# First raw-Bass version of the full DLRM tower: table gathers, pairwise dot products per sample, pair packing and a three-layer MLP over four 128-sample tiles

A Trainium2 kernel in raw Bass, reviewed for correctness before it was run.

## The reference

~~~python
import numpy as np
import jax
import jax.numpy as jnp
def _softmax(x, axis=-1):
    return jax.nn.softmax(x, axis=axis)
def _gelu(x):
    return jax.nn.gelu(x, approximate=True)
def _silu(x):
    return jax.nn.silu(x)
def _sigmoid(x):
    return jax.nn.sigmoid(x)
def _layernorm(x, axis=-1, eps=1e-05):
    m = jnp.mean(x, axis=axis, keepdims=True)
    v = jnp.var(x, axis=axis, keepdims=True)
    return (x - m) / jnp.sqrt(v + eps)
def _scatter_add(tgt, idx, src, axis=0):
    return tgt.at[idx].add(src)
def _segment_sum(src, seg, n):
    return jax.ops.segment_sum(src, seg, n)
kernel_name = 'mk_dlrm_tower_d1_rec_r8_4fa472'
def setup_inputs(seed: int=0):
    np.random.seed(seed)
    _w = jnp.asarray
    def _rec_inputs():
        import jax
        import jax.numpy as jnp
        _tk = jax.random.key(seed)
        ids = jnp.stack([jax.random.randint(jax.random.fold_in(_tk, 200 + f), (512,), 0, v, jnp.int32) for f, v in enumerate([125000, 12500, 1000, 1250, 12500, 12500, 1250, 12500, 1250, 1000, 1000, 1000, 1000, 1000, 1000, 1250, 1000, 12500, 1250, 1000, 12500, 1000, 1250, 1000, 12500, 1000])], axis=1)
        tbl_0 = 0.05 * jax.random.normal(jax.random.fold_in(_tk, 500 + 0), (125000, 128), jnp.float32)
        tbl_1 = 0.05 * jax.random.normal(jax.random.fold_in(_tk, 500 + 1), (12500, 128), jnp.float32)
        tbl_2 = 0.05 * jax.random.normal(jax.random.fold_in(_tk, 500 + 2), (1000, 128), jnp.float32)
        tbl_3 = 0.05 * jax.random.normal(jax.random.fold_in(_tk, 500 + 3), (1250, 128), jnp.float32)
        tbl_4 = 0.05 * jax.random.normal(jax.random.fold_in(_tk, 500 + 4), (12500, 128), jnp.float32)
        tbl_5 = 0.05 * jax.random.normal(jax.random.fold_in(_tk, 500 + 5), (12500, 128), jnp.float32)
        tbl_6 = 0.05 * jax.random.normal(jax.random.fold_in(_tk, 500 + 6), (1250, 128), jnp.float32)
        tbl_7 = 0.05 * jax.random.normal(jax.random.fold_in(_tk, 500 + 7), (12500, 128), jnp.float32)
        tbl_8 = 0.05 * jax.random.normal(jax.random.fold_in(_tk, 500 + 8), (1250, 128), jnp.float32)
        tbl_9 = 0.05 * jax.random.normal(jax.random.fold_in(_tk, 500 + 9), (1000, 128), jnp.float32)
        tbl_10 = 0.05 * jax.random.normal(jax.random.fold_in(_tk, 500 + 10), (1000, 128), jnp.float32)
        tbl_11 = 0.05 * jax.random.normal(jax.random.fold_in(_tk, 500 + 11), (1000, 128), jnp.float32)
        tbl_12 = 0.05 * jax.random.normal(jax.random.fold_in(_tk, 500 + 12), (1000, 128), jnp.float32)
        tbl_13 = 0.05 * jax.random.normal(jax.random.fold_in(_tk, 500 + 13), (1000, 128), jnp.float32)
        tbl_14 = 0.05 * jax.random.normal(jax.random.fold_in(_tk, 500 + 14), (1000, 128), jnp.float32)
        tbl_15 = 0.05 * jax.random.normal(jax.random.fold_in(_tk, 500 + 15), (1250, 128), jnp.float32)
        tbl_16 = 0.05 * jax.random.normal(jax.random.fold_in(_tk, 500 + 16), (1000, 128), jnp.float32)
        tbl_17 = 0.05 * jax.random.normal(jax.random.fold_in(_tk, 500 + 17), (12500, 128), jnp.float32)
        tbl_18 = 0.05 * jax.random.normal(jax.random.fold_in(_tk, 500 + 18), (1250, 128), jnp.float32)
        tbl_19 = 0.05 * jax.random.normal(jax.random.fold_in(_tk, 500 + 19), (1000, 128), jnp.float32)
        tbl_20 = 0.05 * jax.random.normal(jax.random.fold_in(_tk, 500 + 20), (12500, 128), jnp.float32)
        tbl_21 = 0.05 * jax.random.normal(jax.random.fold_in(_tk, 500 + 21), (1000, 128), jnp.float32)
        tbl_22 = 0.05 * jax.random.normal(jax.random.fold_in(_tk, 500 + 22), (1250, 128), jnp.float32)
        tbl_23 = 0.05 * jax.random.normal(jax.random.fold_in(_tk, 500 + 23), (1000, 128), jnp.float32)
        tbl_24 = 0.05 * jax.random.normal(jax.random.fold_in(_tk, 500 + 24), (12500, 128), jnp.float32)
        tbl_25 = 0.05 * jax.random.normal(jax.random.fold_in(_tk, 500 + 25), (1000, 128), jnp.float32)
        _rk = jax.random.fold_in(_tk, 7)
        r_dense = -0.000520686 + 1.00062 * jax.random.normal(jax.random.fold_in(_rk, 101), (512, 128), jnp.float32)
        W_top1 = 0.0456912 * jax.random.normal(jax.random.fold_in(_tk, 801), (479, 512), jnp.float32)
        W_top2 = 0.0441942 * jax.random.normal(jax.random.fold_in(_tk, 802), (512, 256), jnp.float32)
        W_top3 = 0.0625 * jax.random.normal(jax.random.fold_in(_tk, 803), (256, 1), jnp.float32)
        b_top1 = jnp.zeros((512,), jnp.float32)
        b_top2 = jnp.zeros((256,), jnp.float32)
        return (r_dense, ids, tbl_0, tbl_1, tbl_2, tbl_3, tbl_4, tbl_5, tbl_6, tbl_7, tbl_8, tbl_9, tbl_10, tbl_11, tbl_12, tbl_13, tbl_14, tbl_15, tbl_16, tbl_17, tbl_18, tbl_19, tbl_20, tbl_21, tbl_22, tbl_23, tbl_24, tbl_25, W_top1, b_top1, W_top2, b_top2, W_top3)
    r_dense, ids, tbl_0, tbl_1, tbl_2, tbl_3, tbl_4, tbl_5, tbl_6, tbl_7, tbl_8, tbl_9, tbl_10, tbl_11, tbl_12, tbl_13, tbl_14, tbl_15, tbl_16, tbl_17, tbl_18, tbl_19, tbl_20, tbl_21, tbl_22, tbl_23, tbl_24, tbl_25, W_top1, b_top1, W_top2, b_top2, W_top3 = _rec_inputs()
    def _L0_rec_setup():
        import jax, jax.numpy as jnp
        import numpy as np
        B, NUM_EMBS, D = (2048, 26, 128)
        key = jax.random.key(seed)
        k1, k2 = jax.random.split(key)
        dense = jax.random.normal(k1, (B, D), dtype=jnp.float32)
        embs = jax.random.normal(k2, (B, NUM_EMBS, D), dtype=jnp.float32)
        return {'dense': dense, 'embs': embs}
    _L0_rec_all = _L0_rec_setup()
    _L0_rec_in = {k: v for k, v in _L0_rec_all.items() if k in ()}
    del _L0_rec_all
    return {'r_dense': r_dense, 'ids': ids, 'tbl_0': tbl_0, 'tbl_1': tbl_1, 'tbl_2': tbl_2, 'tbl_3': tbl_3, 'tbl_4': tbl_4, 'tbl_5': tbl_5, 'tbl_6': tbl_6, 'tbl_7': tbl_7, 'tbl_8': tbl_8, 'tbl_9': tbl_9, 'tbl_10': tbl_10, 'tbl_11': tbl_11, 'tbl_12': tbl_12, 'tbl_13': tbl_13, 'tbl_14': tbl_14, 'tbl_15': tbl_15, 'tbl_16': tbl_16, 'tbl_17': tbl_17, 'tbl_18': tbl_18, 'tbl_19': tbl_19, 'tbl_20': tbl_20, 'tbl_21': tbl_21, 'tbl_22': tbl_22, 'tbl_23': tbl_23, 'tbl_24': tbl_24, 'tbl_25': tbl_25, 'W_top1': W_top1, 'b_top1': b_top1, 'W_top2': W_top2, 'b_top2': b_top2, 'W_top3': W_top3}
def reference(r_dense, ids, tbl_0, tbl_1, tbl_2, tbl_3, tbl_4, tbl_5, tbl_6, tbl_7, tbl_8, tbl_9, tbl_10, tbl_11, tbl_12, tbl_13, tbl_14, tbl_15, tbl_16, tbl_17, tbl_18, tbl_19, tbl_20, tbl_21, tbl_22, tbl_23, tbl_24, tbl_25, W_top1, b_top1, W_top2, b_top2, W_top3):
    import jax
    import jax.numpy as jnp
    def _L0_rec_ref(dense, embs):
        import jax, jax.numpy as jnp
        import numpy as np
        B, NUM_EMBS, D = (2048, 26, 128)
        T = jnp.concatenate([dense[:, None, :], embs], axis=1)
        N = T.shape[1]
        Z = jnp.einsum('bnd,bmd->bnm', T, T)
        iu0, iu1 = jnp.triu_indices(N, k=1)
        return Z[:, iu0, iu1]
    e = jnp.stack([tbl_0[ids[:, 0]], tbl_1[ids[:, 1]], tbl_2[ids[:, 2]], tbl_3[ids[:, 3]], tbl_4[ids[:, 4]], tbl_5[ids[:, 5]], tbl_6[ids[:, 6]], tbl_7[ids[:, 7]], tbl_8[ids[:, 8]], tbl_9[ids[:, 9]], tbl_10[ids[:, 10]], tbl_11[ids[:, 11]], tbl_12[ids[:, 12]], tbl_13[ids[:, 13]], tbl_14[ids[:, 14]], tbl_15[ids[:, 15]], tbl_16[ids[:, 16]], tbl_17[ids[:, 17]], tbl_18[ids[:, 18]], tbl_19[ids[:, 19]], tbl_20[ids[:, 20]], tbl_21[ids[:, 21]], tbl_22[ids[:, 22]], tbl_23[ids[:, 23]], tbl_24[ids[:, 24]], tbl_25[ids[:, 25]]], axis=1)
    z = _L0_rec_ref(r_dense, e)
    z = z.reshape(z.shape[0], -1)
    h = jnp.concatenate([z, r_dense], axis=1)
    h = jnp.maximum(h @ W_top1 + b_top1, 0.0)
    h = jnp.maximum(h @ W_top2 + b_top2, 0.0)
    y = h @ W_top3
    return y
_drawn_inputs = setup_inputs
def setup_inputs(seed=0):
    import zlib
    import numpy as np
    out = dict(_drawn_inputs(seed))
    spreads = {'b_top1': (0.0, 0.1), 'b_top2': (0.0, 0.1)}
    factors = {}
    for name, (base, spread) in spreads.items():
        noise = np.random.default_rng([zlib.crc32(name.encode()), seed]).standard_normal(out[name].shape)
        drawn = base * np.exp(spread * noise) if base else spread * noise
        out[name] = jnp.asarray(drawn.astype(out[name].dtype))
    for name, factor in factors.items():
        out[name] = (out[name] * factor).astype(out[name].dtype)
    return out
~~~

## The kernel

A first version; none has passed the check yet.

The kernel gathers 26 embedding rows per sample by indirect DMA, transposes them on TensorE and forms the pairwise products of four samples per matmul. It keeps the diagonal blocks, turns them sample-major with 32x32 VectorE transposes and packs the upper triangle with eight rectangle copies whose order is baked into a permuted `W_top1`. The MLP then runs feature-major with its epilogues split between ScalarE and VectorE. All ordering is by hand-written semaphores, with the eight PSUM banks double-buffered by role.

~~~python
import concourse.bass as bass
from concourse import mybir
from contextlib import ExitStack
P = 128
BATCH = 512
TILES = BATCH // P
TABLES = 26
ITEMS = TABLES + 1
SLOT = 32
QUADS = P // SLOT
GROUPS = P // QUADS
ITEM_GROUP = 4
ITEM_GROUPS = -(-ITEMS // ITEM_GROUP)
PARTNERS = ITEMS - 1
GROUPS_PER_BANK = 4
GRAM_BANKS = 2
GRAM_STEPS = GROUPS // (GROUPS_PER_BANK * GRAM_BANKS)
PAIR_COLS = 378
PAIR_CHUNKS = 3
PAIR_K = PAIR_COLS // PAIR_CHUNKS
H1, H2 = 512, 256
H1_CHUNKS, H2_CHUNKS = H1 // P, H2 // P
H1_HALF = H1_CHUNKS // 2
def pair_rectangles():
    return [
        (1, 28, 14, 0, 14, 14),
        (2, 14, 7, 0, 7, 7),
        (4, 7, 3, 0, 4, 3),
        (4, 7, 1, 0, 1, 1),
        (4, 7, 2, 0, 1, 2),
        (4, 7, 5, 3, 2, 2),
        (4, 7, 4, 3, 1, 1),
        (4, 7, 6, 5, 1, 1),
    ]
def pair_order():
    return [
        (g * apart + n0 + n, g * apart + m0 + m)
        for repeats, apart, m0, n0, ms, ns in pair_rectangles()
        for g in range(repeats)
        for m in range(ms)
        for n in range(ns)
    ]
def dlrm_tower(nc, ids, dense, tables, w1_pairs, w1_dense, w2, small, out):
    f32 = mybir.dt.float32
    u32 = mybir.dt.uint32
    ALU = mybir.AluOpType
    ACT = mybir.ActivationFunctionType
    with ExitStack() as ctx:
        def sb(name, shape, dt=f32):
            return ctx.enter_context(nc.sbuf_tensor(name, shape, dt))
        def ps(name, shape):
            return ctx.enter_context(nc.psum_tensor(name, shape, f32))
        def sem(name):
            return ctx.enter_context(nc.semaphore(name))
        index = sb("index", [P, TILES, TABLES], u32)
        rows = sb("rows", [P, TILES, ITEMS, P])
        ident = sb("ident", [P, P])
        items_t = sb("items_t", [P, TILES, GROUPS, QUADS, SLOT])
        dense_t = sb("dense_t", [P, P])
        pair_by_n = sb("pair_by_n", [P, 2, ITEMS, GROUPS])
        pair_by_b = sb("pair_by_b", [P, 36 * SLOT])
        pairs = sb("pairs", [P, PAIR_COLS])
        pairs_t = sb("pairs_t", [PAIR_K, PAIR_CHUNKS, P])
        h1_t = sb("h1_t", [P, H1_CHUNKS, P])
        h2_t = sb("h2_t", [P, H2_CHUNKS, P])
        y = sb("y", [P, TILES])
        w1p = sb("w1p", [PAIR_K, PAIR_CHUNKS, H1])
        w1d = sb("w1d", [P, H1])
        w2s = sb("w2s", [P, H1_CHUNKS, H2])
        smalls = sb("smalls", [P, H1_CHUNKS + 2 * H2_CHUNKS])
        b1 = smalls[:, 0:H1_CHUNKS]
        b2 = smalls[:, H1_CHUNKS:H1_CHUNKS + H2_CHUNKS]
        w3 = smalls[:, H1_CHUNKS + H2_CHUNKS:H1_CHUNKS + 2 * H2_CHUNKS]
        turned = [ps(f"turned{i}", [P, ITEM_GROUP, P]) for i in range(2)]
        gram = [ps(f"gram{i}", [P, GRAM_BANKS, 512]) for i in range(2)]
        mlp = [ps(f"mlp{i}", [P, 4, P]) for i in range(2)]
        ids_in = sem("ids_in")
        dense_in = sem("dense_in")
        w1_in = sem("w1_in")
        w2_in = sem("w2_in")
        small_in = sem("small_in")
        rows_in = [[sem(f"rows_in{t}_{q}") for q in range(ITEM_GROUPS)] for t in range(TILES)]
        ident_zero = sem("ident_zero")
        ident_done = sem("ident_done")
        pads_done = sem("pads_done")
        block_turned = sem("block_turned")
        block_moved = [sem("block_moved_dve"), sem("block_moved_act")]
        gram_done = sem("gram_done")
        gram_moved_dve = sem("gram_moved_dve")
        gram_moved_act = sem("gram_moved_act")
        pairs_by_sample = sem("pairs_by_sample")
        pairs_packed = sem("pairs_packed")
        h1_done = sem("h1_done")
        h1_moved = [sem("h1_moved_act"), sem("h1_moved_dve")]
        h2_done = sem("h2_done")
        h2_moved = [sem("h2_moved_act"), sem("h2_moved_dve")]
        y_done = sem("y_done")
        y_moved = sem("y_moved")
        out_done = sem("out_done")
        def group_items(q):
            return range(ITEM_GROUP * q, min(ITEM_GROUP * (q + 1), ITEMS))
        BLOCKS = ITEM_GROUPS + 1
        def block_bank(t, q):
            return (BLOCKS * t + q) % 2, (BLOCKS * t + q) // 2
        block = ctx.enter_context(nc.Block())
        @block.sync
        def _(sp):
            sp.dma_start(index[:, :, :], ids.rearrange("(p t) f -> p t f", t=TILES).bitcast(u32)).then_inc(ids_in, 16)
            sp.dma_start(rows[:, :, 0, :], dense.rearrange("(p t) d -> p t d", t=TILES)).then_inc(dense_in, 16)
            sp.dma_start(w1p[:, :, :], w1_pairs.rearrange("(c k) n -> k c n", k=PAIR_K)).then_inc(w1_in, 16)
            sp.dma_start(w1d[:, :], w1_dense).then_inc(w1_in, 16)
            sp.dma_start(w2s[:, :, :], w2.rearrange("(c k) n -> k c n", k=P)).then_inc(w2_in, 16)
            sp.dma_start(smalls[:, :], small).then_inc(small_in, 16)
            sp.wait_ge(y_moved, TILES)
            sp.dma_start(out.rearrange("(p t) o -> p (t o)", t=TILES), y[:, :]).then_inc(out_done, 16)
            sp.wait_ge(out_done, 16)
        @block.gpsimd
        def _(pool):
            nc.gpsimd.memset(ident[:, :], 0.0).then_inc(ident_zero, 1)
            pool.wait_ge(ident_zero, 1)
            nc.gpsimd.affine_select(out=ident[:, :], in_=ident[:, :], compare_op=ALU.not_equal, fill=1.0, base=0,
                                    pattern=[[-1, P]], channel_multiplier=1).then_inc(ident_done, 1)
            pool.wait_ge(ids_in, 16)
            for t in range(TILES):
                for q in range(ITEM_GROUPS):
                    for i in group_items(q):
                        if i == 0:
                            continue
                        pool.indirect_dma_start(
                            rows[:, t, i, :], None, tables[i - 1][:, :],
                            bass.IndirectOffsetOnAxis(ap=index[:, t, i - 1:i], axis=0),
                        ).then_inc(rows_in[t][q], 16)
        @block.tensor
        def _(pe):
            pe.wait_ge(ident_done, 1)
            pe.wait_ge(dense_in, 16)
            for t in range(TILES):
                for q in range(ITEM_GROUPS):
                    gathered = len([i for i in group_items(q) if i > 0])
                    bank, before = block_bank(t, q)
                    pe.wait_ge(rows_in[t][q], 16 * gathered)
                    if before:
                        pe.wait_ge(block_moved[bank], before)
                    for k, i in enumerate(group_items(q)):
                        last = nc.tensor.transpose(turned[bank][:, k, :], rows[:, t, i, :], ident[:, :])
                    last.then_inc(block_turned, 1)
                for parity in range(2):
                    bank, before = block_bank(t, ITEM_GROUPS - 1 - parity)
                    pe.wait_ge(block_moved[bank], before + 1)
                pe.wait_ge(pads_done, 1)
                for s in range(GRAM_STEPS):
                    step = GRAM_STEPS * t + s
                    if step >= 2:
                        pe.wait_ge(gram_moved_dve, step - 1)
                        pe.wait_ge(gram_moved_act, step - 1)
                    for bank in range(GRAM_BANKS):
                        for k in range(GROUPS_PER_BANK):
                            group = (s * GRAM_BANKS + bank) * GROUPS_PER_BANK + k
                            samples = items_t[:, t, group, :, :]
                            cols = QUADS * PARTNERS
                            last = nc.tensor.matmul(gram[step % 2][:, bank, cols * k:cols * (k + 1)],
                                                    samples.rearrange("d j i -> d (j i)"), samples[:, :, 1:ITEMS], start=True, stop=True)
                    last.then_inc(gram_done, 1)
                bank, before = block_bank(t, ITEM_GROUPS)
                pe.wait_ge(block_moved[bank], before)
                pe.wait_ge(pairs_packed, t + 1)
                for c in range(PAIR_CHUNKS):
                    last = nc.tensor.transpose(turned[bank][0:PAIR_K, c, :], pairs[:, PAIR_K * c:PAIR_K * (c + 1)], ident[:, :])
                last.then_inc(block_turned, 1)
                if t == 0:
                    pe.wait_ge(w1_in, 32)
                for j in range(H1_CHUNKS):
                    cols = slice(P * j, P * (j + 1))
                    side, k = j // H1_HALF, j % H1_HALF
                    if t > 0 and k == 0:
                        pe.wait_ge(*[(h2_moved[0], t), (y_moved, t)][side])
                    nc.tensor.matmul(mlp[side][:, k, :], w1d[:, cols], dense_t[:, :], start=True, stop=False)
                    if j == 0:
                        pe.wait_ge(block_moved[bank], before + 1)
                    for c in range(PAIR_CHUNKS):
                        last = nc.tensor.matmul(mlp[side][:, k, :], w1p[:, c, cols], pairs_t[:, c, :],
                                                start=False, stop=(c == PAIR_CHUNKS - 1))
                    if k == H1_HALF - 1:
                        last.then_inc(h1_done, 1)
                if t == 0:
                    pe.wait_ge(w2_in, 16)
                pe.wait_ge(h1_moved[0], H1_HALF * (t + 1))
                for j in range(H2_CHUNKS):
                    for c in range(H1_CHUNKS):
                        if j == 0 and c >= H1_HALF:
                            pe.wait_ge(h1_moved[1], H1_HALF * t + c - H1_HALF + 1)
                        last = nc.tensor.matmul(mlp[j][:, 0, :], w2s[:, c, P * j:P * (j + 1)], h1_t[:, c, :],
                                                start=(c == 0), stop=(c == H1_CHUNKS - 1))
                    last.then_inc(h2_done, 1)
                pe.wait_ge(small_in, 16)
                pe.wait_ge(h2_moved[0], t + 1)
                pe.wait_ge(h2_moved[1], t + 1)
                for c in range(H2_CHUNKS):
                    last = nc.tensor.matmul(mlp[1][:, 1, 0:1], h2_t[:, c, :], w3[:, c:c + 1],
                                            start=(c == 0), stop=(c == H2_CHUNKS - 1))
                last.then_inc(y_done, 1)
        def item_view(t, q):
            lo, hi = group_items(q)[0], group_items(q)[-1] + 1
            return items_t[:, t, :, :, lo:hi].rearrange("d g j i -> d i j g")
        def turned_view(t, q):
            bank, _ = block_bank(t, q)
            return turned[bank][:, 0:len(group_items(q)), :].rearrange("d i (j g) -> d i j g", j=QUADS)
        def gram_views(t, s, j):
            cols = QUADS * PARTNERS
            part = slice(SLOT * j, SLOT * (j + 1))
            src = gram[(GRAM_STEPS * t + s) % 2][part, :, 0:GROUPS_PER_BANK * cols]
            src = src.rearrange("n b (k j m) -> n b k j m", j=QUADS, m=PARTNERS)[:, :, :, j, :]
            per_step = GRAM_BANKS * GROUPS_PER_BANK
            dst = pair_by_n[part, t % 2, 0:PARTNERS, per_step * s:per_step * (s + 1)]
            dst = dst.rearrange("n m (b k) -> n b k m", k=GROUPS_PER_BANK)
            return dst, src
        @block.vector
        def _(dve):
            nc.vector.memset(items_t[:, :, :, :, ITEMS:SLOT].rearrange("d t g j i -> d (t g j) i"), 0.0).then_inc(pads_done, 1)
            nc.vector.memset(pair_by_n[:, :, PARTNERS, :], 0.0)
            for t in range(TILES):
                for q in range(ITEM_GROUPS):
                    if block_bank(t, q)[0]:
                        continue
                    dve.wait_ge(block_turned, BLOCKS * t + q + 1)
                    if q == 0:
                        nc.vector.tensor_copy(dense_t[:, :], turned[0][:, 0, :])
                    nc.vector.tensor_copy(item_view(t, q), turned_view(t, q)).then_inc(block_moved[0], 1)
                for s in range(GRAM_STEPS):
                    dve.wait_ge(gram_done, GRAM_STEPS * t + s + 1)
                    for j in range(0, 2):
                        last = nc.vector.tensor_copy(*gram_views(t, s, j))
                    last.then_inc(gram_moved_dve, 1)
                dve.wait_ge(gram_moved_dve, GRAM_STEPS * (t + 1))
                dve.wait_ge(gram_moved_act, GRAM_STEPS * (t + 1))
                nc.vector.transpose(pair_by_b[:, 0:ITEMS * SLOT],
                                    pair_by_n[:, t % 2, :, :].rearrange("n m g -> n (m g)")).then_inc(pairs_by_sample, 1)
                dve.wait_ge(pairs_by_sample, t + 1)
                at = 0
                for repeats, apart, m0, n0, ms, ns in pair_rectangles():
                    first, stride = SLOT * (m0 - 1) + n0, apart * (SLOT + 1)
                    src = pair_by_b[:, first:first + repeats * stride] if repeats > 1 else pair_by_b[:, first:first + SLOT * ms]
                    src = src.rearrange("b (g x) -> b g x", g=repeats)[:, :, 0:min(SLOT * ms, src.shape[1] // repeats)]
                    src = src.rearrange("b g (m n) -> b g m n", m=ms)[:, :, :, 0:ns]
                    size = repeats * ms * ns
                    dst = pairs[:, at:at + size].rearrange("b (g m n) -> b g m n", g=repeats, m=ms)
                    last = nc.vector.tensor_copy(dst, src)
                    at += size
                last.then_inc(pairs_packed, 1)
                if t == 0:
                    dve.wait_ge(small_in, 16)
                dve.wait_ge(h1_done, 2 * t + 2)
                for j in range(H1_HALF, H1_CHUNKS):
                    nc.vector.tensor_scalar(h1_t[:, j, :], mlp[1][:, j - H1_HALF, :], b1[:, j:j + 1], 0.0, ALU.add, ALU.max).then_inc(h1_moved[1], 1)
                dve.wait_ge(h2_done, H2_CHUNKS * t + 2)
                nc.vector.tensor_scalar(h2_t[:, 1, :], mlp[1][:, 0, :], b2[:, 1:2], 0.0, ALU.add, ALU.max).then_inc(h2_moved[1], 1)
                dve.wait_ge(y_done, t + 1)
                nc.vector.tensor_copy(y[:, t:t + 1], mlp[1][:, 1, 0:1]).then_inc(y_moved, 1)
        @block.scalar
        def _(act):
            for t in range(TILES):
                for q in range(ITEM_GROUPS):
                    if not block_bank(t, q)[0]:
                        continue
                    act.wait_ge(block_turned, BLOCKS * t + q + 1)
                    nc.scalar.copy(item_view(t, q), turned_view(t, q)).then_inc(block_moved[1], 1)
                if t >= 2:
                    act.wait_ge(pairs_by_sample, t - 1)
                for s in range(GRAM_STEPS):
                    act.wait_ge(gram_done, GRAM_STEPS * t + s + 1)
                    for j in range(2, QUADS):
                        last = nc.scalar.copy(*gram_views(t, s, j))
                    last.then_inc(gram_moved_act, 1)
                act.wait_ge(block_turned, BLOCKS * (t + 1))
                nc.scalar.copy(pairs_t[:, :, :], turned[1][0:PAIR_K, 0:PAIR_CHUNKS, :]).then_inc(block_moved[1], 1)
                if t == 0:
                    act.wait_ge(small_in, 16)
                act.wait_ge(h1_done, 2 * t + 1)
                for j in range(H1_HALF):
                    nc.scalar.activation(h1_t[:, j, :], mlp[0][:, j, :], ACT.Relu, bias=b1[:, j:j + 1]).then_inc(h1_moved[0], 1)
                act.wait_ge(h2_done, H2_CHUNKS * t + 1)
                nc.scalar.activation(h2_t[:, 0, :], mlp[0][:, 0, :], ACT.Relu, bias=b2[:, 0:1]).then_inc(h2_moved[0], 1)
def kernel(**inputs):
    import numpy as np
    import concourse.bacc as bacc
    from concourse import mybir
    from concourse.bass_utils import run_bass_kernel_spmd as run
    nc = bacc.Bacc("TRN2", target_bir_lowering=False, num_devices=1)
    arrays = {}
    def put(name, a):
        arrays[name] = a = np.ascontiguousarray(a)
        return nc.dram_tensor(name, a.shape, mybir.dt.from_np(a.dtype), kind="ExternalInput").ap()
    w1 = np.asarray(inputs["W_top1"])
    order = pair_order()
    w1_pairs = np.zeros((PAIR_COLS, H1), w1.dtype)
    for row, (n, m) in enumerate(order):
        if m < ITEMS:
            w1_pairs[row] = w1[n * ITEMS - n * (n + 1) // 2 + m - n - 1]
    n_pairs = ITEMS * (ITEMS - 1) // 2
    small = np.concatenate([
        np.asarray(inputs["b_top1"]).reshape(H1_CHUNKS, P).T,
        np.asarray(inputs["b_top2"]).reshape(H2_CHUNKS, P).T,
        np.asarray(inputs["W_top3"]).reshape(H2_CHUNKS, P).T,
    ], axis=1)
    args = [put("ids", inputs["ids"]), put("dense", inputs["r_dense"])]
    tables = [put(f"tbl_{f}", inputs[f"tbl_{f}"]) for f in range(TABLES)]
    args += [tables, put("w1_pairs", w1_pairs), put("w1_dense", w1[n_pairs:]), put("w2", inputs["W_top2"]), put("small", small)]
    out = nc.dram_tensor("y_out", (BATCH, 1), mybir.dt.float32, kind="ExternalOutput").ap()
    dlrm_tower(nc, *args, out)
    r = run(nc, [arrays], core_ids=[0])
    return r.results[0]["y_out"]
~~~

## The check

The check is the build for the chip, then a run in the instruction-level simulator with its race detector on. The run must end, and the outputs must be finite and agree with the reference within bounds. The ways it can end:

A. it passes
B. a data race: two accesses to the same memory (SBUF, PSUM or DRAM) that nothing orders, a PSUM bank conflict among them
C. a semaphore race: a wait that different increments can meet, or an increment or clear that is not ordered with a wait and can change what the wait sees
D. deadlock or hang: instructions wait on each other for ever, whether the build finds the cycle, the simulator stops, or the run times out
E. NaN or inf turns up in an output or on the way
F. wrong values: finite, but they differ from the reference by more than the check allows
G. a read of memory that was never written or still holds another tile's data, or an access out of bounds
H. the build refuses the kernel: no space, an operand or instruction that the hardware rules do not allow, or a check of the builder such as low-precision accumulation
I. the chip stops the program with an error

## The review, before the run

**Space.** SBUF use is about 149 KiB per partition, mostly `rows` (54 KiB) and `items_t` (64 KiB). PSUM is 1+1+2+2+1+1 = 8 banks, an exact fit. About 50 semaphores are used.

**Transpose banks.** `BLOCKS` is 8, so `block_bank(t, q)` gives bank `q % 2` and a count of `4t + q//2`. VectorE moves q = 0, 2, 4, 6. ScalarE moves q = 1, 3, 5 and then the pair block as q = 7. Each makes four increments per tile.
- Before the products, PE waits for 4t+4 on bank 0 and 4t+3 on bank 1, which covers all seven groups.
- The `dense_t` copy precedes the bank 0 increment on the same in-order engine. It is rewritten only after the next tile's `block_turned`, which PE raises after its last read.

**Gram banks.** PE at `step` waits for `step - 1` from both movers, so the copy of step-2 is finished. The output is 4×104 = 416 columns per bank, and every column read was written. Each group is `start=True, stop=True`, so clearing written-bits across the bank loses no sum.

**Two engines on one gram bank.** VectorE reads partitions 0–63 and ScalarE 64–127 of the same banks with no order between them. The Trainium skill's PSUM page says a collision needs the same bank and the same 32-partition quadrant, so this split is legal. A checker that works on whole banks would object.

**`pair_by_n`.** Rows 0–25 are written by four steps of eight groups on all four quadrants. Row 26 is zeroed in both halves. The transpose waits on both `gram_moved` semaphores at 4(t+1), and the VectorE one also covers the earlier memset. Reuse of a half is guarded on ScalarE by `act.wait_ge(pairs_by_sample, t - 1)`, and VectorE has already waited on its own transpose.

**Packing.** The rectangles total 196+98+48+4+8+16+4+4 = 378 = 28·27/2. The address is 32(m-1)+n, with a stride of 33·`apart` between repeats.
- The widest slice ends at 192+924 = 1116, inside 1152 columns.
- The highest element touched is 26·32+26 = 858, below the 864 written, so the unwritten tail is never read.
- Copy order g, m, n equals `pair_order()`. The weight index is the row-major `triu` index, and pairs with item 27 get zero weights.

**Sample order.** Column s = 32j+g of `turned` goes to group g, slot j. The block transpose returns it to partition 32j+g, matching `dense_t`. Batch index p·4+t is used for ids, dense and output alike.

**MLP banks.** ScalarE alone reads `mlp[0]` and VectorE alone reads `mlp[1]`.
- `h1_done` rises twice per tile.
- Layer 2 writes `mlp[0]` after `h1_moved[0]` ≥ 2t+2, and `mlp[1]` after `h1_moved[1]` ≥ 2t+2.
- The last layer waits for both `h2_moved`. The next tile waits for `h2_moved[0]` and `y_moved` at t.
- Accumulation groups in one bank never overlap.

**Gathers.** Each `rows_in[t][q]` gets three or four DMAs, and PE waits for the full 16·`gathered`. `w1_in` is waited at 32 for its two DMAs. `index` and `ident` are waited for before use.

**Deadlock.** PE's order per tile is turn, product, pair turn, MLP. Both movers follow the same order, and no wait needs a later increment.

**Uninitialised reads.** `items_t` pads 27–31 are zeroed and PE waits on `pads_done`. That memset interleaves with ScalarE's item copies but shares no bytes with them.

**Numerics.** Everything is fp32, with no division or exponent.

**Least trust.** First, the shared gram banks, which are safe only if conflicts are judged per quadrant. Second, builder acceptance of a `[128, 4, 26]` moving operand against a flat `[128, 104]` output; the element counts agree.

A 0.68, B 0.11, C 0.02, D 0.03, E 0.01, F 0.04, G 0.03, H 0.07, I 0.01

Forecast: A

## The result

The version passed the check.

## Why

The check passed, so the build, the race detector and the comparison all accepted this version. No earlier try and no run with a part left out is shown. The mechanisms below come from the code, and the slips named are not run.

**Gram banks, two readers.** Both movers wait for the same `gram_done` value and then read the same banks of one `gram` tensor. VectorE takes `for j in range(0, 2)`, partitions 0–63, and ScalarE takes `range(2, QUADS)`, partitions 64–127. The Trainium skill's PSUM page places a collision at bank and 32-partition quadrant, and these halves share no quadrant. Splitting each bank by column within a quadrant would have put both engines on one bank and quadrant with nothing between them.

**Gram banks, reuse.** PE at `step` waits for `step - 1` from both movers. Steps count from 0, so that value means step − 2 has been copied, and step − 2 used the same buffer. A wait of `step - 2` would let the matmul overwrite products still being read.

**Transpose banks.** Eight blocks per tile alternate over two banks, four each. Counting the pair block as block 7 keeps `(BLOCKS * t + q) // 2` equal to the moves already made in that bank. PE then needs `before + 1` before it reads `pairs_t`. With `BLOCKS` left at 7 the parity would change from tile to tile, while the pair move is fixed to ScalarE and `turned[1]`.

**VectorE reading its own output.** `pair_by_n` is written by two engines, and the transpose waits on both `gram_moved` semaphores at 4(t+1). The packing copies read `pair_by_b` only after `dve.wait_ge(pairs_by_sample, t + 1)`. Without that line, queue order alone would stand between a VectorE write and a VectorE read.

**Reuse across tiles.**
- ScalarE refills a `pair_by_n` half after `act.wait_ge(pairs_by_sample, t - 1)`, which means tile t − 2 has been transposed.
- `pairs` and `dense_t` are rewritten only after VectorE has seen `block_turned` go past the previous tile's eighth increment. For `dense_t`, the next tile's first increment also follows the previous tile's layer-1 matmuls in PE order.
- `pairs_t` and `h1_t` are rewritten only after next-tile `block_turned` or `h1_done` increments. PE raises these after its earlier reads.

**MLP banks.** ScalarE alone reads `mlp[0]`, and VectorE alone reads `mlp[1]`. Layer 1 of a later tile waits for `h2_moved[0]` or `y_moved` at t. Each accumulation group closes before the next `start=True` in its bank, so clearing the written-bits cannot drop an open sum.

**Layout.** Transposed column 32j+g goes to group g, slot j. The product of item n lands on partition 32j+n, and the 32×32 transpose returns the sample to partition 32j+g, as in `dense_t`. Reversing `(j g)` in `turned_view` would keep every shape legal and pair the products of every sample in a tile but the first and the last with another sample's dense features.

**Padding.** Items 27–31 are zeroed under `pads_done`, and row 26 of `pair_by_n` is zeroed. The packed pairs with item 27 are therefore finite and also meet zero weights. The furthest element read is column 858 of the 864 written.

The pass does not say by which rule the detector judged the shared gram bank, nor how close any wait was to mattering.

## On a chip

The Trainium skill's PSUM page reports accesses by two engines to different quadrants of one bank as clean on trn2, which supports the gram split. Nothing shown times the kernel or runs it on a chip, so the indirect gathers and the fp32 matmul accuracy there stay open.

## The review in hindsight

The forecast was right. The deciding step was to set the gram views against the collision rule: "VectorE reads partitions 0–63 and ScalarE 64–127 of the same banks", judged per quadrant. Counting `block_bank` with the pair block as q = 7 closed the other main risk. The worry about the `[128, 4, 26]` moving operand against a flat `[128, 104]` output was settled by the build.

There is one real gap. The review checks reuse of `pair_by_n`, `dense_t` and the PSUM banks, but never says what protects `pairs`, `pairs_t`, `h1_t`, `h2_t` or `pair_by_b` when the next tile rewrites them. None is double-buffered and none has a semaphore of its own for "free again". They are safe because waits made for other reasons, such as `dve.wait_ge(block_turned, BLOCKS * t + q + 1)`, already follow the last read. That deserved a line for each buffer.

The deadlock paragraph is also short, although the in-order argument it gives does hold.

## What to carry to other kernels

When two engines drain one PSUM bank at once, check the split by 32-partition quadrant, because disjoint columns are not enough. When banks rotate through one running block count, include every user of the bank in that count and work out the wait value for the first block of the second tile. For each single buffer rewritten every trip, name the wait that proves its last reader is done, even when that wait was written for another purpose.
